# A change to a kernel

A Trainium2 kernel in raw Bass. Each change is traced through the code before it is run; then its result is given, and at the end why.

## The inputs

From the reference program:

~~~python
kernel_name = 'mk_xattn_ffn_d1_seqx_r4_ae4b90'
~~~

The reference program's inputs, by name, type and shape:

~~~text
x: float32 [4, 512, 512]
ctx_512: float32 [4, 512, 128]
L0_xattn_W0: float32 [8, 128, 64]
L0_xattn_a_self0: float32 [8, 64]
L0_xattn_a_neigh0: float32 [8, 64]
L0_xattn_b0: float32 [8, 64]
L0_xattn_W1: float32 [8, 512, 64]
L0_xattn_a_self1: float32 [8, 64]
L0_xattn_a_neigh1: float32 [8, 64]
L0_xattn_b1: float32 [8, 64]
L0_ffn_W1: float32 [2048, 512]
L0_ffn_W2: float32 [512, 2048]
~~~

## The kernel

This version passes the check below. Parts that the changes do not touch are left out, as marked.

~~~python
import concourse.bass as bass
from concourse import mybir
from contextlib import ExitStack
FP32 = mybir.dt.float32
FP16 = mybir.dt.float16
BF16 = mybir.dt.bfloat16
ALU = mybir.AluOpType
ACT = mybir.ActivationFunctionType
AX = mybir.AxisListType
P = 128
G, N, F_IN = 4, 512, 128
H, F_OUT = 8, 64
D = H * F_OUT
FF = 2048
RT = N // P
NT = G * RT
KD = D // P
KF = FF // P
FC = FF // D
HK = KF // 2
# ... lines 21 to 25 left out
ROUND16 = 1536.0
class Chain:
    def __init__(self, eng, sem, base=0):
        self.eng, self.sem, self.base, self.n = eng, sem, base, 0
# ... lines 30 to 32 left out
    def add(self, ins):
        self.n += 1
        ins.then_inc(self.sem, 1)
def general_attention(nc, A, x2, ident, sb, pb, sem):
# ... lines 37 to 40 left out
    hT = sb("gp_hT", [P, KD, N], FP32)
    W = [sb("gp_gat_w0", [P, 1, D], FP32), sb("gp_gat_w1", [P, KD, D], FP32)]
# ... lines 43 to 69 left out
    const_in, x_in, t_out, t_in = sem("g_const_in"), sem("g_x_in"), sem("g_t_out"), sem("g_t_in")
    chain, v_ready, var_ready, rstd_ready, mask_ready = (sem(s) for s in (
        "g_chain", "g_v_ready", "g_var_ready", "g_rstd_ready", "g_mask_ready"))
# ... lines 73 to 80 left out
    with nc.Block() as block:
# ... lines 82 to 106 left out
        def _(pe):
# ... lines 108 to 110 left out
            with pe.Fori(0, G) as g:
                pe.wait_ge(x_in, 32 * g + 32)
                for l in range(2):
                    XT = ctxT if l == 0 else hT
# ... lines 115 to 274 left out
def feed_forward(nc, A, x2, wq, wdeq, ident16, sb, pb, sem):
# ... lines 276 to 292 left out
    hid = sb("gp_hidden", [P, 2, FF], FP32)
    ham = sb("gp_h_absmax", [P, 2, 4], FP32)
# ... lines 295 to 298 left out
    ps_1 = [pb(f"gp_ps_1_{i}", [P, D], FP32) for i in range(2)]
    ps_h = [pb(f"gp_ps_h_{i}", [P, HK * P], FP16) for i in range(2)]
    ps_2 = pb("gp_ps_2", [P, D], FP32)
    half_set, chain, xvar, xrstd, xq, xdq_ready = (sem(s) for s in (
        "f_half_set", "f_chain", "f_xvar", "f_xrstd", "f_xq", "f_xdq"))
    xT, xqT_ready, f1, silu, hq, hT, hqT_a, hqT_b, f2, outr = (sem(s) for s in (
        "f_xT", "f_xqT", "f_f1", "f_silu", "f_hq", "f_hT", "f_hqT_a", "f_hqT_b", "f_f2", "f_out"))
    stored = [sem(f"f_stored{i}") for i in range(2)]
    with nc.Block() as block:
# ... lines 308 to 323 left out
        def _(pe):
# ... lines 325 to 336 left out
            def hidden(n, j, first=False):
                pe.wait_ge(xqT_ready, n + 1)
                for c in range(FC):
                    if not (first and c < 2):
                        pe.wait_ge(silu, FC * n + c - 1)
                    for kc in range(KD):
                        last = nc.tensor.matmul(ps_1[c % 2][:], xqT[:, j, kc, :], w1q[:, kc, c * D:(c + 1) * D],
                                                start=(kc == 0), stop=(kc == KD - 1))
                    last.then_inc(f1, 1)
            def project(n, j, first=False):
# ... lines 347 to 349 left out
                for c in range(HK):
                    last = nc.tensor.transpose(ps_h[0][:, c * P:(c + 1) * P], h16[:, j, c * P:(c + 1) * P], ident16[:])
# ... lines 352 to 354 left out
                for c in range(HK):
                    last = nc.tensor.transpose(ps_h[1][:, c * P:(c + 1) * P],
# ... lines 357 to 361 left out
                for kc in range(KF):
                    if kc == HK:
                        pe.wait_ge(hqT_b, n + 1)
                    last = nc.tensor.matmul(ps_2[:], hqT[:, j, kc, :], w2q[:, kc, :],
# ... lines 366 to 388 left out
        def _(act):
# ... lines 390 to 404 left out
            def copy_hT(n, j):
                act.wait_ge(hT, 2 * n + 1)
                if not (isinstance(n, int) and n < 2):
                    act.wait_ge(f2, n - 1)
                nc.scalar.activation(hqT[:, j, 0:HK].rearrange("p c n -> p (c n)"), ps_h[0][:], ACT.Copy,
                                     bias=-ROUND16).then_inc(hqT_a, 1)
# ... lines 411 to 431 left out
        def _(dve):
            def dequant_x():
                nc.vector.tensor_scalar(xdq[:], xan[:], wdeq[:, 0:1], None, ALU.mult).then_inc(xdq_ready, 1)
            PER_X, PER_T = RT * 4 + 1 + 4, 4
            def prepare_x(g, link):
# ... lines 437 to 449 left out
                for t in range(RT):
                    link.add(nc.vector.tensor_reduce(xam[:, t:t + 1], xc[:, t, :], AX.X, ALU.max,
                                                     apply_absolute_value=True))
# ... lines 453 to 461 left out
                for t in range(RT):
                    qv = q16[:, g % 2, t, :] if isinstance(g, int) else \
                        q16[:, bass.ds(g % 2, 1), t, :].rearrange("p o d -> p (o d)")
                    last = nc.vector.tensor_scalar(qv, xc[:, t, :], xA[:, t:t + 1], ROUND16, ALU.mult, ALU.add)
                last.then_inc(xq, 1)
            def round_h(n, j, link, first=False):
                dve.wait_ge(silu, FC * (n + 1))
                link(nc.vector.tensor_reduce(ham[:, j, 0:1], hid[:, j, :], AX.X, ALU.max, apply_absolute_value=True))
                link(nc.vector.tensor_scalar(ham[:, j, 1:2], ham[:, j, 0:1], QMIN_SCALE, 1.0 / QMAX, ALU.max, ALU.mult))
                link(nc.vector.reciprocal(ham[:, j, 2:3], ham[:, j, 1:2]))
                link(nc.vector.tensor_scalar(ham[:, j, 3:4], ham[:, j, 1:2], wdeq[:, 1:2], None, ALU.mult))
                if not first:
                    dve.wait_ge(hT, 2 * (n - 1))
                nc.vector.tensor_scalar(h16[:, j, :], hid[:, j, :], ham[:, j, 2:3], ROUND16,
                                        ALU.mult, ALU.add).then_inc(hq, 1)
            def copy_hT(n, j, first=False):
                dve.wait_ge(hT, 2 * n + 2)
                if not first:
                    dve.wait_ge(f2, n - 1)
                nc.vector.tensor_scalar(hqT[:, j, HK:KF].rearrange("p c n -> p (c n)"), ps_h[1][:], -ROUND16, None,
                                        ALU.add).then_inc(hqT_b, 1)
            def result(n, j, first=False):
                dve.wait_ge(f2, n + 1)
                if not first:
                    dve.wait_ge(stored[j], 8 * (n - j))
                xv = x2[:, n, :] if isinstance(n, int) else x2[:, bass.ds(n, 1), :].rearrange("p o d -> p (o d)")
                nc.vector.scalar_tensor_tensor(out=res[:, j, :], in0=ps_2[:], scalar=ham[:, j, 3:4], in1=xv,
                                               op0=ALU.mult, op1=ALU.add).then_inc(outr, 1)
# ... lines 490 to 501 left out
            per_g, base = RT * PER_T + PER_X, link.n
# ... lines 503 to 521 left out
def wait(eng, sem, value):
    if not isinstance(value, int) or value > 0:
        eng.wait_ge(sem, value)
# ... lines 525 to 528 left out
def one_neighbour(nc, A, wq, wdeq, ident, ident16, verdict, sb, pb, sem):
    NS = 6
    PC = FF
    X = sb("x_all", [P, NT, D], FP32)
    raw = sb("w_raw", [P, NS, PC], FP32)
    slot = [[0, 1, 2, 3], [4, 5, 0, 1]]
    w16 = sb("w_rounded", [P, 2, PC], FP16)
# ... lines 536 to 538 left out
    ones = sb("ones", [P, P], FP32)
    w0 = sb("w0", [P, D], FP32)
    w1 = sb("w1", [P, KD, D], FP32)
    b0T = sb("b0T", [P, KD], FP32)
# ... lines 543 to 547 left out
    idx = sb("idx", [P, NT, 1], mybir.dt.uint32)
    idx2 = sb("idx2", [P, NT, 1], mybir.dt.uint32)
    cg = sb("ctx_gathered", [P, RT, F_IN], FP32)
    yT = sb("yT", [P, N], FP32)
    E = sb("elu_exp", [P, 2, D], FP32)
    hT = sb("hT", [P, KD, N], FP32)
    gb = sb("gat_out", [P, 2, D], FP32)
    junk = sb("squares", [P, D], FP32)
# ... lines 556 to 565 left out
    xdq = sb("x_dequant", [P, 2, 2], FP32)
    nhalf = sb("neg_half", [P, 2], FP32)
    phalf = sb("half", [P, 64], FP32)
    rest = sb("wait_carrier", [P, 1], FP32)
# ... lines 570 to 575 stand in the diff
    b1h = h16[0:96, 0, 0:2 * D].bitcast(BF16).rearrange("p (k d) -> p k d", k=2)
    hqT = sb("hqT", [P, 2, KF, P], BF16)
    res = sb("result", [P, 2, D], FP32)
    norms = sb("norms", [P, 10], FP32)
    rown = sb("ctx_norms", [P, NT], FP32)
# ... lines 581 to 586 stand in the diff
    slack = sb("slack", [P, 1], FP32)
    a_row, b0_row = raw[0:1, 4, :], raw[0:1, 5, 0:D]
    ps_x = pb("ps_x", [P, D], FP16)
    ps_1 = [pb(f"ps_1_{i}", [P, D], FP32) for i in range(2)]
    ps_h = [pb(f"ps_h_{i}", [P, HK * P], FP16) for i in range(2)]
    ps_2 = pb("ps_2", [P, D], FP32)
    ps_g = [pb(f"ps_g{i}", [P, D], FP32) for i in range(2)]
    idx_dram = nc.dram_tensor("idx_scratch", [NT * P, 1], mybir.dt.uint32)
    idx_v = idx_dram.ap().rearrange("(g p t) o -> p g (t o)", g=G, t=RT)
    ctx_rows = A["ctx"].rearrange("g n f -> (g n) f")
    x_v = A["x"].rearrange("g (p t) d -> p g (t d)", t=RT)
    out_v = A["out"].rearrange("g (p t) d -> p g (t d)", t=RT)
    ff_v = [A["ff1"].rearrange("(c p) f -> p c f", p=P), A["ff2"].rearrange("(c p) d -> p c d", p=P)]
# ... lines 600 to 616 stand in the diff
            def load_x(g):
                sp.dma_start(X[:, g * RT:(g + 1) * RT, :].rearrange("p t d -> p (t d)"), x_v[:, g, :]).then_inc(x_in[g], 16)
            def load_piece(i, c):
                dst, src = raw[:, slot[i][c], :], ff_v[i]
                n = KD if i == 0 else KF
                src = src[:, c * n // KD:(c + 1) * n // KD, :].rearrange("p c f -> p (c f)") if i == 0 else \
                    src[:, c * n // KD:(c + 1) * n // KD, :]
                if i:
                    dst = dst.rearrange("p (c f) -> p c f", f=D)
                sp.dma_start(dst, src).then_inc(ff_in[i][c], 16)
            load_x(0)
            sp.dma_start(w0[:], A["w0"]).then_inc(w0_in, 16)
# ... lines 629 to 644 stand in the diff
            sp.wait_ge(rounded, KD + 2)
            sp.dma_start(a_row, A["a_flat"]).then_inc(row_in, 16)
            sp.dma_start(b0_row, A["b0row"]).then_inc(row_in, 16)
            with sp.Fori(0, G) as g:
                for t in range(RT):
                    j = t % 2
                    sp.wait_ge(outr, RT * g + t + 1)
                    sp.dma_start(out_v[:, bass.ds(g, 1), t * D:(t + 1) * D], res[:, j:j + 1, :]).then_inc(stored[j], 16)
            for j in range(2):
                sp.wait_ge(stored[j], 16 * (NT // 2))
        @block.gpsimd
        def _(pool):
            for n, i in enumerate((ident, ident16)):
                nc.gpsimd.memset(i[:], 0.0).then_inc(id_set, 1)
                pool.wait_ge(id_set, 2 * n + 1)
# ... lines 660 to 681 stand in the diff
            def add_x(n, j):
                pool.wait_ge(g1_done, n + 1)
                x = at(X, n)
                nc.gpsimd.tensor_tensor(x, x, gb[:, j, :], ALU.add).then_inc(x2_done, 1)
            def root(m):
                pool.wait_ge(xvar, m + 1)
                nc.gpsimd.tensor_tensor(xrs[:], xve[:], nhalf[:], ALU.pow).then_inc(xrstd, 1)
            second_places(0)
# ... lines 690 to 705 stand in the diff
            nc.gpsimd.tensor_tensor(rms[:], rms[:], phalf[:, 0:NT], ALU.pow).then_inc(pow2_out, 1)
        @block.tensor
        def _(pe):
# ... lines 709 to 725 stand in the diff
                    if t == 0:
                        pe.wait_ge(h0_done, KD * (g + 1))
                    if t >= 2:
                        pe.wait_ge(g1_done, RT * g + t - 1)
                    ps = ps_g[(t + 1) % 2]
                    nc.tensor.matmul(ps[:], sel[:], b1p[:], start=True, stop=False)
                    for c in range(KD):
                        last = nc.tensor.matmul(ps[:], hT[:, c, t * P:(t + 1) * P], w1[:, c, :],
                                                start=False, stop=(c == KD - 1))
                    last.then_inc(g1_mm, 1)
            def transpose_x(n, i):
                if i % 2 == 0:
                    pe.wait_ge(xq, n // 2 + 1 if isinstance(n, int) else (n - i) // 2 + i // 2 + 1)
                wait(pe, xqT_ready, n)
                for c in range(KD):
                    last = nc.tensor.transpose(ps_x[:, c * P:(c + 1) * P],
                                               q16[:, i // 2, i % 2, c * P:(c + 1) * P], ident16[:])
                last.then_inc(xT, 1)
            w1q = wq[0][:].rearrange("p (c f) -> p c f", c=KD)
# ... lines 745 to 750 stand in the diff
                        last = nc.tensor.matmul(ps_1[c % 2][:], xqT[:, j, kc, :], w1q[:, kc, c * D:(c + 1) * D],
                                                start=(kc == 0), stop=(kc == KD - 1))
                    last.then_inc(f1, 1)
            def transpose_h(n, j):
                pe.wait_ge(hq, n + 1)
                for b, copied in enumerate((hqT_a, hqT_b)):
                    wait(pe, copied, n)
                    for c in range(HK):
                        k = b * HK + c
# ... lines 760 to 813 stand in the diff
                act.wait_ge(ff_in[i][c], 16)
                wait(act, asq_done, KD * i + c)
                nc.scalar.activation(hid[:, 1, :], raw[:, slot[i][c], :], ACT.Abs,
                                     accum_out=wsums[:, i, c:c + 1]).then_inc(asq_done, 1)
            def round_piece(i, c):
                n = KD * i + c
# ... lines 820 to 832 stand in the diff
                    nc.scalar.activation(E[:, (t + 1) % 2, :], ps_g[(t + 1) % 2][:], ACT.Exp).then_inc(e1, 1)
            def squares(g):
                act.wait_ge(x_in[g], 16)
                for t in range(RT):
                    n = RT * g + t
                    wait(act, sq_done, n)
                    nc.scalar.activation(junk[:], X[:, n, :], ACT.Square,
                                         accum_out=sumsq[:, n:n + 1]).then_inc(sq_done, 1)
            def copy_xT(n, j):
                act.wait_ge(xT, n + 1)
                wait(act, f1, FC * (n - 1))
                nc.scalar.activation(xqT[:, j].rearrange("p c n -> p (c n)"), ps_x[:], ACT.Copy,
                                     bias=-ROUND16).then_inc(xqT_ready, 1)
            def silus(n, i):
                if i % 2 == 0:
                    act.wait_ge(xdq_ready, (n - i) // 2 + i // 2 + 1)
                wait(act, hq, n - 1)
                for c in range(FC):
                    act.wait_ge(f1, FC * n + c + 1)
                    nc.scalar.activation(hid[:, i % 2, c * D:(c + 1) * D], ps_1[c % 2][:], ACT.Silu,
                                         scale=xdq[:, i // 2, i % 2:i % 2 + 1]).then_inc(silu, 1)
            def copy_hT(n, j):
                act.wait_ge(hTt, 2 * n + 1)
# ... lines 856 to 905 stand in the diff
                link(nc.vector.max(top[:, n, :], X[:, n, :]))
                link(nc.vector.max_index(place[:, n % 2, :], top[:, n, :], X[:, n, :]))
                nc.vector.tensor_scalar(idx[:, n, :], place[:, n % 2, 0:1], float(N - 1), float(n // RT * N),
                                        ALU.min, ALU.add).then_inc(idx_ready, 1)
            def split_b1():
                dve.wait_ge(b_in, 32)
                link(nc.vector.memset(sel[:], 0.0))
                for k in range(3):
                    last = nc.vector.memset(sel[32 * k:32 * k + 1, :], 1.0)
                last.then_inc(sel_set, 1)
# ... lines 916 to 922 left out
            def weight_scale(i):
                dve.wait_ge(asq_done, KD * (i + 1))
                nc.vector.tensor_reduce(wsum[:, i:i + 1], wsums[:, i, :], AX.X, ALU.add).then_inc(summed, 2)
                dve.wait_ge(wtotal, i + 1)
# ... lines 927 to 945 stand in the diff
                    n = RT * g + t
                    k = (t + 1) % 2
                    dve.wait_ge(e1, n + 1)
                    link(nc.vector.tensor_scalar(E[:, k, :], E[:, k, :], 1.0, -1.0, ALU.min, ALU.add))
                    wait(dve, x2_done, n - 1)
                    nc.vector.tensor_tensor(gb[:, t % 2, :], ps_g[k][:], E[:, k, :], ALU.max).then_inc(g1_done, 1)
            def statistics(g, q):
                dve.wait_ge(x2_done, RT * g + 2 * q + 2)
                for t in range(2):
                    link.add(nc.vector.bn_stats(xst[:, t, :], at(X, RT * g + 2 * q + t)))
                dve.wait_ge(chain, link.base + link.n)
# ... lines 957 to 959 left out
                dve.wait_ge(chain, link.base + link.n)
# ... lines 961 to 964 left out
                dve.wait_ge(chain, link.base + link.n)
                link(nc.vector.tensor_reduce(xam[:], xc[:], AX.X, ALU.max, apply_absolute_value=True))
            def round_x(g, q):
                dve.wait_ge(xrstd, 2 * g + q + 1)
                link(nc.vector.tensor_tensor(xan[:], xam[:], xrs[:], ALU.mult))
                link(nc.vector.tensor_scalar(xan[:], xan[:], QMIN_SCALE, 1.0 / QMAX, ALU.max, ALU.mult))
                link(nc.vector.reciprocal(xiv[:], xan[:]))
                link(nc.vector.tensor_tensor(xA[:], xiv[:], xrs[:], ALU.mult))
                wait(dve, silu, FC * (RT * (g - 1) + 2 * q + 2))
                nc.vector.tensor_scalar(xdq[:, q, :], xan[:], wdeq[:, 0:1], None, ALU.mult).then_inc(xdq_ready, 1)
                for t in range(2):
                    last = nc.vector.tensor_scalar(q16[:, q, t, :], xc[:, t, :], xA[:, t:t + 1], ROUND16,
# ... lines 977 to 984 stand in the diff
                wait(dve, hTt, 2 * (n - 1))
                nc.vector.tensor_scalar(h16[:, j, :], hid[:, j, :], ham[:, j, 2:3], ROUND16,
                                        ALU.mult, ALU.add).then_inc(hq, 1)
            def copy_hT(n, j):
                dve.wait_ge(hTt, 2 * n + 2)
                wait(dve, f2, n - 1)
                nc.vector.tensor_scalar(hqT[:, j, HK:KF].rearrange("p c n -> p (c n)"), ps_h[1][:], -ROUND16, None,
                                        ALU.add).then_inc(hqT_b, 1)
            def result(n, j):
                dve.wait_ge(chain, link.base + link.n)
                dve.wait_ge(f2, n + 1)
# ... lines 996 to 1026 stand in the diff
                dve.wait_ge(n_mm, 1)
                link.add(nc.vector.memset(sq0[:, 10:16], 0.0))
                link.add(nc.vector.memset(sq0[:, 48:64], 0.0))
                link.add(nc.vector.tensor_reduce(sq0[:, 0:1], ps_g[1][0:1, 0:P], AX.X, ALU.max))
                link(nc.vector.tensor_copy(sq0[:, 2:10], ps_g[0][0:1, 1:9]))
                link.add(nc.vector.tensor_copy(sq0[:, 10:11], ps_g[0][0:1, 0:1]))
                link(nc.vector.tensor_scalar(rms[:], sumsq[:], 1.0 / N, EPS, ALU.mult, ALU.add))
                dve.sem_inc(pow_in, 1)
                dve.sem_inc(pow2_in, 1)
            def bound_rest():
# ... lines 1037 to 1047 left out
                nc.vector.tensor_scalar(small[:, 8:9], small[:, 6:7], 2.1 / -MASK_VAL, 256.0 / -MASK_VAL,
                                        ALU.mult, ALU.add).then_inc(c_ready, 1)
            def row_slack():
                dve.wait_ge(c_mm, 1)
                dve.wait_ge(pow2_out, 1)
# ... lines 1053 to 1056 left out
                link(nc.vector.scalar_tensor_tensor(out=far[:, 0, :], in0=rms[:], scalar=bnd[:], in1=far[:, 0, :],
                                                    op0=ALU.mult, op1=ALU.add))
                link(nc.vector.tensor_tensor(far[:, 1, :], top[:, :, 0], top[:, :, 1], ALU.subtract))
                link(nc.vector.tensor_tensor(far[:, 1, :], far[:, 1, :], far[:, 0, :], ALU.subtract))
                nc.vector.tensor_reduce(slack[:], far[:, 1, :], AX.X, ALU.min).then_inc(v_in, 1)
            link = Chain(dve, chain)
            link.add(nc.vector.memset(ones[:], 1.0))
            dve.wait_ge(chain, link.n)
            dve.sem_inc(ones_set, 1)
            dve.wait_ge(x_in[0], 16)
# ... lines 1067 to 1107 stand in the diff
        def scope(c):
            return (lambda n, s, d: c.enter_context(nc.sbuf_tensor(n, s, d)),
                    lambda n, s, d: c.enter_context(nc.psum_tensor(n, s, d)),
                    lambda n: c.enter_context(nc.semaphore(n)))
        sb, pb, sem = scope(ctx)
        ident = sb("ident", [P, P], FP32)
        ident16 = sb("ident16", [P, P], FP16)
        verdict = sb("verdict", [1, 1], mybir.dt.int32)
        wq = [sb("w1q", [P, KD * FF], BF16), sb("w2q", [P, KF * D], BF16)]
        wdeq = sb("w_dequant", [P, 2], FP32)
# ... lines 1118 to 1154 left out
~~~

## The check

Each version is built for the chip and then run in the instruction-level simulator with its race detector on. The run must end, and the outputs must be finite and agree with the reference within bounds. A version can fail by a data race, a semaphore race, a deadlock, NaN or inf, wrong values, a read of memory that it has not written, or a refusal by the build. The simulator fills memory that was never written with NaN and refuses most reads of bytes that still belong to an earlier tile.

## Change 1, to the kernel above

~~~diff
--- before.py
+++ after.py
@@ -570,6 +570,7 @@
     q16 = sb("x_rounded", [P, 2, 2, D], FP16)
     xqT = sb("xqT", [P, 2, KD, P], BF16)
     hid = sb("hidden", [P, 2, FF], FP32)
+    hmx = sb("h_chunk_max", [P, FC], FP32)
     ham = sb("h_absmax", [P, 2, 4], FP32)
     h16 = sb("h_rounded", [P, 2, FF], FP16)
     b1r = hid[0:96, 0, 0:2 * D].rearrange("p (k d) -> p k d", k=2)
@@ -581,6 +582,7 @@
     sq0 = sb("squared_row", [1, 64], FP32)
     rt0 = sb("root_row", [1, 64], FP32)
     small = sb("small", [1, 16], FP32)
+    warm = sb("warm", [1, 2], FP32)
     bnd = sb("bound", [P, 1], FP32)
     rms = sb("rms", [P, NT], FP32)
     far = sb("far", [P, 2, NT], FP32)
@@ -600,17 +602,24 @@
     names = ("id_set ones_set sel_set half_set chain summed wtotal scaled rounded clipped wq_done idx_ready "
              "b1_ready yT_mm yT_cp h0_mm e0 h0_done g1_mm e1 g1_done sq_done x2_done xvar xrstd xq xdq_ready "
              "xT xqT_ready f1 silu hq hTt hqT_a hqT_b f2 outr asq_done norm_sq norm_ready n_mm pow_in pow_out "
-             "c_ready c_mm v_in v_mm verdict_ready pow2_in pow2_out").split()
+             "c_ready warmed c_mm v_in v_mm verdict_ready pow2_in pow2_out").split()
     S = {n: sem("s_" + n) for n in names}
     (id_set, ones_set, sel_set, half_set, chain, summed, wtotal, scaled, rounded, clipped, wq_done, idx_ready,
      b1_ready, yT_mm, yT_cp, h0_mm, e0, h0_done, g1_mm, e1, g1_done, sq_done, x2_done, xvar, xrstd, xq, xdq_ready,
      xT, xqT_ready, f1, silu, hq, hTt, hqT_a, hqT_b, f2, outr, asq_done, norm_sq, norm_ready, n_mm, pow_in, pow_out,
-     c_ready, c_mm, v_in, v_mm, verdict_ready, pow2_in, pow2_out) = (S[n] for n in names)
+     c_ready, warmed, c_mm, v_in, v_mm, verdict_ready, pow2_in, pow2_out) = (S[n] for n in names)
     x_in = [sem(f"s_x_in{g}") for g in range(G)]
     ff_in = [[sem(f"s_ff_in{i}_{c}") for c in range(KD)] for i in range(2)]
     w0_in, w1_in, b_in, ctx_in, row_in = (sem(f"s_{n}") for n in ("w0_in", "w1_in", "b_in", "ctx_in", "row_in"))
-    idx_out, idx2_in, cg_in = (sem(f"s_{n}") for n in ("idx_out", "idx2_in", "cg_in"))
+    idx_out, cg_in = [sem("s_idx_out0"), sem("s_idx_out")], sem("s_cg_in")
+    idx2_in = [sem(f"s_idx2_in{t}") for t in range(RT)]
     stored = [sem(f"s_stored{i}") for i in range(2)]
+    def store_places(eng, g):
+        eng.dma_start(idx_v[:, g, :], idx[:, g * RT:(g + 1) * RT, :].rearrange("p t o -> p (t o)")).then_inc(idx_out[min(g, 1)], 16)
+    def first_banks(g):
+        if isinstance(g, int) and g < 2:
+            return ps_1[0], [ps_g[1], ps_1[1], ps_g[0], ps_1[0]]
+        return ps_g[0], [ps_g[1], ps_g[0], ps_g[1], ps_g[0]]
     with nc.Block() as block:
         @block.sync
         def _(sp):
@@ -629,16 +638,20 @@
             sp.dma_start(b0T[:], A["b0T"]).then_inc(b_in, 16)
             sp.dma_start(b1[:], A["b"][1].partition_broadcast(96)).then_inc(b_in, 16)
             load_x(1)
+            sp.wait_ge(x_in[0], 16)
             sp.dma_start(w1[:], A["w1"].rearrange("(c p) d -> p c d", p=P)).then_inc(w1_in, 16)
-            for c in range(KD):
-                load_piece(0, c)
+            sp.wait_ge(w1_in, 16)
             load_x(2)
-            for c in range(2):
-                load_piece(1, c)
+            sp.wait_ge(x_in[2], 16)
             load_x(3)
-            for c in range(2, KD):
-                sp.wait_ge(rounded, c - 1)
-                load_piece(1, c)
+            sp.wait_ge(x_in[3], 16)
+            pieces = [(i, c) for i in range(2) for c in range(KD)]
+            for n, (i, c) in enumerate(pieces):
+                if n >= 2:
+                    sp.wait_ge(ff_in[pieces[n - 2][0]][pieces[n - 2][1]], 16)
+                if (i, c) >= (1, 2):
+                    sp.wait_ge(rounded, c - 1)
+                load_piece(i, c)
             sp.wait_ge(rounded, 3)
             sp.dma_start(raw[:, 2, :].rearrange("p (t f) -> p t f", f=F_IN),
                          A["ctx"].rearrange("g (t p) f -> p (g t) f", p=P)).then_inc(ctx_in, 16)
@@ -660,22 +673,25 @@
                 nc.gpsimd.affine_select(out=i[:], in_=i[:], compare_op=ALU.not_equal, fill=1.0, base=0,
                                         pattern=[[-1, P]], channel_multiplier=1).then_inc(id_set, 1)
             nc.gpsimd.memset(nhalf[:], -0.5)
+            nc.gpsimd.memset(warm[:], 0.0).then_inc(id_set, 1)
             nc.gpsimd.memset(phalf[:], 0.5).then_inc(half_set, 1)
             pool.wait_ge(half_set, 1)
             def second_places(g):
-                pool.wait_ge(idx_ready, RT * (g + 1))
-                pool.dma_start(idx_v[:, g, :], idx[:, g * RT:(g + 1) * RT, :].rearrange("p t o -> p (t o)")
-                               ).then_inc(idx_out, 16)
-                pool.wait_ge(idx_out, 16 * (g + 1))
+                if g:
+                    pool.wait_ge(idx_ready, RT * (g + 1))
+                    store_places(pool, g)
+                    pool.wait_ge(idx_out[1], 16 * g)
+                else:
+                    pool.wait_ge(idx_out[0], 16)
                 for t in range(RT):
                     n = RT * g + t
                     nc.gpsimd.indirect_dma_start(
                         out=idx2[:, n, :], out_offset=None, in_=idx_dram.ap(),
-                        in_offset=bass.IndirectOffsetOnAxis(ap=idx[:, n, :], axis=0)).then_inc(idx2_in, 16)
+                        in_offset=bass.IndirectOffsetOnAxis(ap=idx[:, n, :], axis=0)).then_inc(idx2_in[t], 16)
             def gather(g):
-                pool.wait_ge(idx2_in, 16 * RT * (g + 1))
                 wait(pool, yT_mm, g)
                 for t in range(RT):
+                    pool.wait_ge(idx2_in[t], 16 * (g + 1))
                     nc.gpsimd.indirect_dma_start(
                         out=cg[:, t, :], out_offset=None, in_=ctx_rows,
                         in_offset=bass.IndirectOffsetOnAxis(ap=idx2[:, RT * g + t, :], axis=0)).then_inc(cg_in, 16)
@@ -690,16 +706,22 @@
             gather(0)
             second_places(1)
             gather(1)
-            for g in range(G):
+            for g in range(2):
                 for t in range(RT):
                     add_x(RT * g + t, t % 2)
-                    if t % 2:
-                        root(2 * g + t // 2)
-                if g == 0:
-                    second_places(2)
-                    second_places(3)
-                if g + 2 < G:
-                    gather(g + 2)
+                    if g == 0 and t % 2:
+                        root(t // 2)
+            second_places(2)
+            gather(2)
+            second_places(3)
+            for g in range(1, G):
+                for q in range(2):
+                    root(2 * g + q)
+                if g == 1:
+                    gather(3)
+                if g + 1 < G:
+                    for t in range(RT):
+                        add_x(RT * (g + 1) + t, t % 2)
             pool.wait_ge(pow_in, 1)
             nc.gpsimd.tensor_tensor(rt0[:], sq0[:], phalf[0:1, :], ALU.pow).then_inc(pow_out, 1)
             pool.wait_ge(pow2_in, 1)
@@ -709,17 +731,23 @@
             def weight_total(i):
                 pe.wait_ge(summed, 2 * i + 2)
                 nc.tensor.matmul(ps_2[:, i:i + 1], ones[:], wsum[:, i:i + 1], start=True, stop=True).then_inc(wtotal, 1)
-            def gat_first(g):
-                wait(pe, g1_done, RT * g)
+            def gat_transpose(g):
+                if not (isinstance(g, int) and g < 2):
+                    pe.wait_ge(g1_done, RT * g)
                 pe.wait_ge(cg_in, 16 * RT * (g + 1))
                 for t in range(RT):
-                    last = nc.tensor.transpose(ps_g[0][:, t * P:(t + 1) * P], cg[:, t, :], ident[:])
+                    last = nc.tensor.transpose(first_banks(g)[0][:, t * P:(t + 1) * P], cg[:, t, :], ident[:])
                 last.then_inc(yT_mm, 1)
-                pe.wait_ge(yT_cp, g + 1)
-                for c in range(KD):
-                    if c >= 2:
+            def gat_first(g, pieces=range(KD)):
+                early = isinstance(g, int) and g < 2
+                for c in pieces:
+                    if c == 0:
+                        pe.wait_ge(yT_cp, g + 1)
+                    if early and c in (0, 2):
+                        wait(pe, g1_done, RT * g - 1 + c // 2)
+                    if not early and c >= 2:
                         pe.wait_ge(h0_done, KD * g + c - 1)
-                    nc.tensor.matmul(ps_g[(c + 1) % 2][:], w0[:, c * P:(c + 1) * P], yT[:],
+                    nc.tensor.matmul(first_banks(g)[1][c][:], w0[:, c * P:(c + 1) * P], yT[:],
                                      start=True, stop=True).then_inc(h0_mm, 1)
             def gat_second(g, tiles):
                 for t in tiles:
@@ -745,6 +773,8 @@
             w2q = wq[1][:].rearrange("p (c d) -> p c d", c=KF)
             def hidden(n, j):
                 pe.wait_ge(xqT_ready, n + 1)
+                if isinstance(n, int) and n == 0:
+                    pe.wait_ge(h0_done, KD * 2)
                 for c in range(FC):
                     wait(pe, silu, FC * n + c - 1)
                     for kc in range(KD):
@@ -760,54 +790,77 @@
                         last = nc.tensor.transpose(ps_h[b][:, c * P:(c + 1) * P], h16[:, j, k * P:(k + 1) * P],
                                                    ident16[:])
                     last.then_inc(hTt, 1)
-            def project(n, j):
-                wait(pe, outr, n)
-                pe.wait_ge(hqT_a, n + 1)
-                for kc in range(KF):
-                    if kc == HK:
-                        pe.wait_ge(hqT_b, n + 1)
+            def project(n, j, part):
+                if part == 0:
+                    wait(pe, outr, n)
+                pe.wait_ge((hqT_a, hqT_b)[part], n + 1)
+                for kc in range(part * HK, (part + 1) * HK):
                     last = nc.tensor.matmul(ps_2[:], hqT[:, j, kc, :], w2q[:, kc, :],
                                             start=(kc == 0), stop=(kc == KF - 1))
-                last.then_inc(f2, 1)
-            def body(g, final=False):
+                if part == 1:
+                    last.then_inc(f2, 1)
+            def body(g, gat=True, final=False):
                 for i in range(RT):
                     n = RT * g + i
+                    transpose_h(n, i % 2)
                     if not (final and i == RT - 1):
                         hidden(n + 1, (i + 1) % 2)
-                    if not final and i < 2:
-                        if i == 0:
-                            gat_first(g + 1)
-                        gat_second(g + 1, (2 * i, 2 * i + 1))
-                    transpose_h(n, i % 2)
+                    if gat and i == 0:
+                        gat_transpose(g + 1)
+                    project(n, i % 2, 0)
+                    if gat and i == 0:
+                        gat_first(g + 1, (0, 1))
+                    if final and i == RT - 1:
+                        slack_row()
+                    project(n, i % 2, 1)
+                    if gat and i == 0:
+                        gat_first(g + 1, (2, 3))
+                    if gat and i in (1, 2):
+                        gat_second(g + 1, (2 * i - 2,))
                     if not (final and i >= 2):
                         transpose_x(n + 2, (i + 2) % RT)
-                    project(n, i % 2)
+                    if gat and i in (1, 2):
+                        gat_second(g + 1, (2 * i - 1,))
+                    if final and i == 1:
+                        norm_sums()
+                    if final and i == 2:
+                        spread_bound()
+            def norm_sums():
+                pe.wait_ge(norm_ready, 1)
+                nc.tensor.matmul(ps_g[0][0:1, 0:9], ones[:, 0:1], norms[:, 1:10], start=True, stop=True)
+                nc.tensor.transpose(ps_g[1][0:1, 0:P], norms[:, 0:1], ident[:]).then_inc(n_mm, 1)
+            def spread_bound():
+                pe.wait_ge(c_ready, 1)
+                nc.tensor.matmul(ps_g[0][:, 16:17], ones[0:1, :], small[0:1, 8:9], start=True, stop=True).then_inc(c_mm, 1)
+            def slack_row():
+                pe.wait_ge(v_in, 1)
+                nc.tensor.transpose(ps_g[1][0:1, 0:P], slack[:], ident[:]).then_inc(v_mm, 1)
             pe.wait_ge(id_set, 4)
             pe.wait_ge(ones_set, 1)
             pe.wait_ge(w0_in, 16)
+            gat_transpose(0)
             gat_first(0)
             pe.wait_ge(w1_in, 16)
             pe.wait_ge(sel_set, 1)
             pe.wait_ge(b1_ready, 1)
-            gat_second(0, range(RT))
+            gat_second(0, (0, 1, 2))
+            gat_transpose(1)
+            gat_second(0, (3,))
+            gat_first(1)
+            gat_second(1, (0,))
             weight_total(0)
+            gat_second(1, (1, 2))
             transpose_x(0, 0)
+            gat_second(1, (3,))
             transpose_x(1, 1)
             pe.wait_ge(wq_done, KD)
             hidden(0, 0)
             weight_total(1)
             pe.wait_ge(scaled, 2)
-            body(0)
+            body(0, gat=False)
             with pe.Fori(1, G - 1) as g:
                 body(g)
-            pe.wait_ge(norm_ready, 1)
-            nc.tensor.matmul(ps_g[0][0:1, 0:9], ones[:, 0:1], norms[:, 1:10], start=True, stop=True)
-            nc.tensor.transpose(ps_g[1][0:1, 0:P], norms[:, 0:1], ident[:]).then_inc(n_mm, 1)
-            pe.wait_ge(c_ready, 1)
-            nc.tensor.matmul(ps_g[0][:, 16:17], ones[0:1, :], small[0:1, 8:9], start=True, stop=True).then_inc(c_mm, 1)
-            body(G - 1, final=True)
-            pe.wait_ge(v_in, 1)
-            nc.tensor.transpose(ps_g[1][0:1, 0:P], slack[:], ident[:]).then_inc(v_mm, 1)
+            body(G - 1, gat=False, final=True)
         @block.scalar
         def _(act):
             def sum_piece(i, c):
@@ -820,13 +873,22 @@
                 wait(act, wq_done, n - 1)
                 nc.scalar.activation(w16[:, c % 2, :], raw[:, slot[i][c], :], ACT.Copy, scale=wscale[:, i:i + 1],
                                      bias=ROUND16).then_inc(rounded, 1)
+            def copy_yT(g):
+                act.wait_ge(yT_mm, g + 1)
+                wait(act, h0_mm, KD * g)
+                nc.scalar.copy(yT[:], first_banks(g)[0][:]).then_inc(yT_cp, 1)
             def gat_first(g):
-                act.wait_ge(yT_mm, g + 1)
-                nc.scalar.copy(yT[:], ps_g[0][:]).then_inc(yT_cp, 1)
                 for c in range(KD):
                     act.wait_ge(h0_mm, KD * g + c + 1)
-                    nc.scalar.activation(E[:, (c + 1) % 2, :], ps_g[(c + 1) % 2][:], ACT.Exp,
+                    if isinstance(g, int) and g < 2:
+                        if c >= 2:
+                            act.wait_ge(h0_done, KD * g + c - 1)
+                        else:
+                            wait(act, g1_done, RT * g - 1 + c if g else 0)
+                    nc.scalar.activation(E[:, (c + 1) % 2, :], first_banks(g)[1][c][:], ACT.Exp,
                                          bias=b0T[:, c:c + 1]).then_inc(e0, 1)
+            def warm_silu():
+                nc.scalar.activation(warm[0:1, 1:2], warm[0:1, 0:1], ACT.Silu).then_inc(warmed, 1)
             def gat_second(g, tiles):
                 for t in tiles:
                     act.wait_ge(g1_mm, RT * g + t + 1)
@@ -856,50 +918,76 @@
                 wait(act, f2, n - 1)
                 nc.scalar.activation(hqT[:, j, 0:HK].rearrange("p c n -> p (c n)"), ps_h[0][:], ACT.Copy,
                                      bias=-ROUND16).then_inc(hqT_a, 1)
-            def body(g, final=False):
+            def body(g, gat=True, final=False, between=()):
                 for i in range(RT):
                     n = RT * g + i
+                    copy_hT(n, i % 2)
                     if not (final and i == RT - 1):
                         silus(n + 1, (i + 1) % RT)
-                    if not final and i < 2:
-                        if i == 0:
-                            gat_first(g + 1)
-                        gat_second(g + 1, (2 * i, 2 * i + 1))
-                    copy_hT(n, i % 2)
+                    if gat and i == 0:
+                        copy_yT(g + 1)
+                        gat_first(g + 1)
+                    if gat and i in (1, 2):
+                        gat_second(g + 1, (2 * i - 2,))
                     if not (final and i >= 2):
                         copy_xT(n + 2, i % 2)
+                    if gat and i in (1, 2):
+                        gat_second(g + 1, (2 * i - 1,))
+                    if gat and i < 3:
+                        act.wait_ge(warmed, 3 * (g - 1) + i + 1)
+                        warm_silu()
+                    if i < len(between):
+                        between[i]()
+            def square_ctx():
+                act.wait_ge(ctx_in, 16)
+                nc.scalar.activation(raw[:, 3, :], raw[:, 2, :], ACT.Square).then_inc(norm_sq, 1)
+                nc.scalar.activation(junk[:], w0[:], ACT.Square, accum_out=norms[:, 1:2]).then_inc(norm_sq, 1)
+                nc.scalar.activation(raw[:, 0, :], w1[:].rearrange("p c d -> p (c d)"), ACT.Square).then_inc(norm_sq, 1)
+            def square_rows():
+                act.wait_ge(row_in, 32)
+                nc.scalar.activation(raw[0:1, 1, :], a_row, ACT.Square).then_inc(norm_sq, 1)
+                act.wait_ge(norm_sq, 4)
+                nc.scalar.activation(junk[0:1, :], b0_row, ACT.Square, accum_out=sq0[:, 1:2]).then_inc(norm_sq, 1)
+            act.wait_ge(id_set, 5)
+            warm_silu()
+            squares(0)
+            act.wait_ge(idx_ready, RT)
+            store_places(act, 0)
+            squares(1)
+            squares(2)
+            squares(3)
             act.wait_ge(b_in, 32)
-            squares(0)
+            copy_yT(0)
             gat_first(0)
             for t in range(RT):
+                gat_second(0, (t,))
+                if t == 2:
+                    copy_yT(1)
                 sum_piece(0, t)
-                gat_second(0, (t,))
+            gat_first(1)
+            gat_second(1, (0,))
             act.wait_ge(scaled, 1)
-            for c in range(KD):
-                round_piece(0, c)
-            squares(1)
+            round_piece(0, 0)
+            gat_second(1, (1,))
+            round_piece(0, 1)
+            gat_second(1, (2,))
             copy_xT(0, 0)
+            round_piece(0, 2)
+            gat_second(1, (3,))
             copy_xT(1, 1)
+            round_piece(0, 3)
+            for c in range(2):
+                sum_piece(1, c)
             silus(0, 0)
-            for c in range(KD):
+            for c in range(2, KD):
                 sum_piece(1, c)
             act.wait_ge(scaled, 2)
             for c in range(KD):
                 round_piece(1, c)
-            squares(2)
-            squares(3)
-            body(0)
-            act.wait_ge(ctx_in, 16)
-            nc.scalar.activation(raw[:, 3, :], raw[:, 2, :], ACT.Square).then_inc(norm_sq, 1)
-            nc.scalar.activation(junk[:], w0[:], ACT.Square, accum_out=norms[:, 1:2]).then_inc(norm_sq, 1)
-            nc.scalar.activation(raw[:, 0, :], w1[:].rearrange("p c d -> p (c d)"), ACT.Square).then_inc(norm_sq, 1)
-            act.wait_ge(row_in, 32)
-            nc.scalar.activation(raw[0:1, 1, :], a_row, ACT.Square).then_inc(norm_sq, 1)
-            act.wait_ge(norm_sq, 4)
-            nc.scalar.activation(junk[0:1, :], b0_row, ACT.Square, accum_out=sq0[:, 1:2]).then_inc(norm_sq, 1)
+            body(0, gat=False)
             with act.Fori(1, G - 1) as g:
                 body(g)
-            body(G - 1, final=True)
+            body(G - 1, gat=False, final=True, between=(square_ctx, square_rows))
         @block.vector
         def _(dve):
             def index(n):
@@ -927,19 +1015,19 @@
                 link(nc.vector.tensor_scalar(wdeq[:, i:i + 1], ps_2[:, i:i + 1], 1.0 / (D * FF), QMIN_SCALE,
                                              ALU.mult, ALU.max))
                 nc.vector.reciprocal(wscale[:, i:i + 1], wdeq[:, i:i + 1]).then_inc(scaled, 1)
-            def clip_pieces(i):
-                for c in range(KD):
-                    dve.wait_ge(rounded, KD * i + c + 1)
-                    link(nc.vector.tensor_scalar(w16[:, c % 2, :], w16[:, c % 2, :], ROUND16 - 1, ROUND16 + 1,
-                                                 ALU.max, ALU.min))
-                    nc.vector.tensor_scalar(wq[i][:, c * PC:(c + 1) * PC], w16[:, c % 2, :], -ROUND16, None,
-                                            ALU.add).then_inc(wq_done, 1)
+            def clip_piece(i, c):
+                dve.wait_ge(rounded, KD * i + c + 1)
+                link(nc.vector.tensor_scalar(w16[:, c % 2, :], w16[:, c % 2, :], ROUND16 - 1, ROUND16 + 1,
+                                             ALU.max, ALU.min))
+                nc.vector.tensor_scalar(wq[i][:, c * PC:(c + 1) * PC], w16[:, c % 2, :], -ROUND16, None,
+                                        ALU.add).then_inc(wq_done, 1)
             def gat_first(g):
                 for c in range(KD):
                     k = (c + 1) % 2
+                    ps = first_banks(g)[1][c]
                     dve.wait_ge(e0, KD * g + c + 1)
                     link(nc.vector.tensor_scalar(E[:, k, :], E[:, k, :], 1.0, -1.0, ALU.min, ALU.add))
-                    nc.vector.scalar_tensor_tensor(out=hT[:, c, :], in0=ps_g[k][:], scalar=b0T[:, c:c + 1],
+                    nc.vector.scalar_tensor_tensor(out=hT[:, c, :], in0=ps[:], scalar=b0T[:, c:c + 1],
                                                    in1=E[:, k, :], op0=ALU.add, op1=ALU.max).then_inc(h0_done, 1)
             def gat_second(g, tiles):
                 for t in tiles:
@@ -977,8 +1065,12 @@
                                                    ALU.mult, ALU.add)
                 last.then_inc(xq, 1)
             def round_h(n, j):
-                dve.wait_ge(silu, FC * (n + 1))
-                link(nc.vector.tensor_reduce(ham[:, j, 0:1], hid[:, j, :], AX.X, ALU.max, apply_absolute_value=True))
+                for c in range(FC):
+                    dve.wait_ge(silu, FC * n + c + 1)
+                    link.add(nc.vector.tensor_reduce(hmx[:, c:c + 1], hid[:, j, c * D:(c + 1) * D], AX.X, ALU.max,
+                                                     apply_absolute_value=True))
+                dve.wait_ge(chain, link.base + link.n)
+                link(nc.vector.tensor_reduce(ham[:, j, 0:1], hmx[:], AX.X, ALU.max))
                 link(nc.vector.tensor_scalar(ham[:, j, 1:2], ham[:, j, 0:1], QMIN_SCALE, 1.0 / QMAX, ALU.max, ALU.mult))
                 link(nc.vector.reciprocal(ham[:, j, 2:3], ham[:, j, 1:2]))
                 link.add(nc.vector.tensor_scalar(ham[:, j, 3:4], ham[:, j, 1:2], wdeq[:, 1:2], None, ALU.mult))
@@ -996,31 +1088,38 @@
                 wait(dve, stored[j], 8 * (n - j))
                 nc.vector.scalar_tensor_tensor(out=res[:, j, :], in0=ps_2[:], scalar=ham[:, j, 3:4], in1=at(X, n),
                                                op0=ALU.mult, op1=ALU.add).then_inc(outr, 1)
-            def body(g, final=False, between=()):
-                between = list(between)
+            def body(g, gat=True, final=False, between=()):
                 for i in range(RT):
                     n = RT * g + i
-                    round_h(n, i % 2)
                     if not (isinstance(n, int) and n == 0):
                         result(n - 1, (i - 1) % 2)
-                    if not final:
-                        if i == 0:
-                            gat_first(g + 1)
-                        if i < 2:
-                            gat_second(g + 1, (2 * i, 2 * i + 1))
-                        if i in (1, 2):
-                            statistics(g + 1, i - 1)
                     copy_hT(n, i % 2)
-                    if not final and i in (1, 2):
-                        round_x(g + 1, i - 1)
-                    if between:
-                        between.pop(0)()
+                    if i == 0:
+                        round_x(g, 1)
+                    if not (final and i == RT - 1):
+                        round_h(n + 1, (i + 1) % 2)
+                    if gat and i == 0:
+                        gat_first(g + 1)
+                    if not final and i == 2:
+                        statistics(g + 1, 0)
+                    if gat and i in (1, 2):
+                        gat_second(g + 1, (2 * i - 2,))
+                    if not final and i == 2:
+                        round_x(g + 1, 0)
+                    if gat and i in (1, 2):
+                        gat_second(g + 1, (2 * i - 1,))
+                    if not final and i == 3:
+                        statistics(g + 1, 1)
+                    if i < len(between):
+                        between[i]()
             def norm_squares():
-                dve.wait_ge(norm_sq, 5)
+                dve.wait_ge(norm_sq, 3)
                 link(nc.vector.tensor_reduce(rown[:], raw[:, 3, :].rearrange("p (t f) -> p t f", f=F_IN), AX.X, ALU.add))
                 link.add(nc.vector.tensor_reduce(norms[:, 0:1], rown[:], AX.X, ALU.max))
                 link.add(nc.vector.tensor_reduce(norms[:, 2:10], raw[:, 0, :].rearrange("p (c h o) -> p h c o", c=KD, o=F_OUT),
                                                  AX.XY, ALU.add))
+            def row_squares():
+                dve.wait_ge(norm_sq, 5)
                 link(nc.vector.tensor_reduce(sq0[:, 16:48], raw[0:1, 1, :].rearrange("p (a o) -> p a o", o=F_OUT), AX.X, ALU.add))
                 dve.sem_inc(norm_ready, 1)
             def bound():
@@ -1067,41 +1166,49 @@
             for t in range(RT):
                 index(t)
             split_b1()
-            dve.wait_ge(x_in[1], 16)
-            for t in range(RT):
-                index(RT + t)
+            for g in (1, 2):
+                dve.wait_ge(x_in[g], 16)
+                for t in range(RT):
+                    index(RT * g + t)
             dve.wait_ge(w0_in, 16)
             gat_first(0)
-            gat_second(0, (0, 1))
-            gat_second(0, (2, 3))
+            dve.wait_ge(x_in[3], 16)
+            for t in range(RT):
+                gat_second(0, (t,))
+                index(RT * 3 + t)
+            gat_first(1)
             weight_scale(0)
             statistics(0, 0)
+            gat_second(1, (0,))
             round_x(0, 0)
+            clip_piece(0, 0)
+            gat_second(1, (1,))
+            clip_piece(0, 1)
+            gat_second(1, (2,))
             statistics(0, 1)
-            round_x(0, 1)
-            clip_pieces(0)
-            for g in range(2, G):
-                dve.wait_ge(x_in[g], 16)
-                for t in range(RT):
-                    index(RT * g + t)
+            clip_piece(0, 2)
+            gat_second(1, (3,))
+            clip_piece(0, 3)
+            round_h(0, 0)
             weight_scale(1)
-            clip_pieces(1)
-            body(0)
-            norm_squares()
+            for c in range(KD):
+                clip_piece(1, c)
+            body(0, gat=False)
             base = link.n
-            per_g = RT * 4 + KD + RT + 2 * (2 + 1 + 2 + 2 + 1) + 2 * 4
+            per_g = RT * (FC + 4) + KD + RT + 2 * (2 + 1 + 2 + 2 + 1) + 2 * 4
             with dve.Fori(1, G - 1) as g:
                 link = Chain(dve, chain, base + (g - 1) * per_g)
                 body(g)
                 assert link.n == per_g, (link.n, per_g)
             link = Chain(dve, chain, base + (G - 2) * per_g)
-            bound()
-            bound_rest()
-            body(G - 1, final=True, between=[row_slack])
-            result(NT - 1, (NT - 1) % 2)
+            def bounds():
+                bound()
+                bound_rest()
+            body(G - 1, gat=False, final=True, between=(norm_squares, row_squares, bounds, row_slack))
             dve.wait_ge(v_mm, 1)
             link(nc.vector.tensor_reduce(small[:, 9:10], ps_g[1][0:1, 0:P], AX.X, ALU.min))
             nc.vector.tensor_scalar(verdict[:], small[:, 9:10], 0.0, None, ALU.is_gt).then_inc(verdict_ready, 1)
+            result(NT - 1, (NT - 1) % 2)
             dve.wait_ge(verdict_ready, 1)
 def attention_and_feed_forward(nc, A):
     with ExitStack() as ctx:
~~~

### Trace

1. Hunks in order.
- New `hmx` [P,4] and `warm` [1,2]; new semaphore `warmed`.
- `idx_out` is split in two, `idx2_in` in four; `store_places` and `first_banks` (banks ps_1, ps_g) are added.
- SP: the loads are paced by `x_in`, `w1_in`, `ff_in`.
- Pool: `warm` memset on `id_set`; store of group 0 moves to ACT; per-t waits in `gather`; `add_x`/`root` order changed.
- PE: `gat_transpose` split off, groups 0 and 1 done before the loop, `project` in halves, norm work moved into the last body.
- ACT: `copy_yT`, `warm_silu`, new prologue and body order.
- DVE: `clip_piece`, chunked `round_h`, new body and prologue order, `per_g` changed.

2. SP. Piece n waits for piece n-2. (1,2) goes to slot 0 after `rounded` 1, and (1,3) to slot 1 after `rounded` 2. ctx goes to slot 2 after 3; the rows go to slots 4 and 5 after 6. Every overwritten slot has been rounded. x_in[3] depends only on earlier DMAs, so ACT's four `squares` can finish. Closed.

3. Index path. ACT waits `idx_ready` 4, then stores group 0; Pool waits `idx_out[0]` 16. Later groups wait `idx_out[1]` at 16, 32, 48, one store each. Can a store of group g+1 meet the indirect reads of idx_dram for g? `gather(g)` waits `idx2_in[t]` at 16*(g+1) for all t before the next `second_places`. Closed by that line, which also gives each semaphore one DMA in flight.

4. `warmed`. The first `warm_silu` gives 1. Trip g=1 waits 1, 2, 3 and leaves 4; g=2 waits 4, 5, 6. `warm[0:1,0:1]` is written by the fifth `id_set` increment, and ACT waits 5. Closed.

5. PSUM of the early groups. `first_banks(0)` puts yT in ps_1[0] and products in ps_g[1], ps_1[1], ps_g[0], ps_1[0]. Product c=3 overwrites yT's bank only after `yT_cp` 1, waited at c=0. For g=1, c=0 waits `g1_done` 3 and c=2 waits 4, freeing ps_g[1] (tile 2) and ps_g[0] (tile 3). `hidden(0,0)` waits `h0_done` 8 before using ps_1. Closed.

6. Pool against DVE in the new prologue. Pool after `gather(1)`: `for g in range(2)`, each t `add_x(RT * g + t, t % 2)`, then `if g == 0 and t % 2: root(t // 2)`. Issue order: add_x(0), add_x(1), root(0), add_x(2), add_x(3), root(1), add_x(4), and so on. `root(m)` starts with `pool.wait_ge(xvar, m + 1)`, so root(1) needs xvar 2.
DVE after `gat_first(1)`: weight_scale(0), statistics(0,0), gat_second(1,(0,)), round_x(0,0), clip_piece(0,0), gat_second(1,(1,)), clip_piece(0,1), gat_second(1,(2,)), statistics(0,1).
`gat_second` holds `wait(dve, x2_done, n - 1)` with n = RT*g+t.

7. Trip by trip. statistics(0,0) waits x2_done 2: add_x(0) and add_x(1) give it. xvar becomes 1, and root(0) passes. gat_second(1,(0,)) has n=4 and waits x2_done 3: add_x(2) gives it. gat_second(1,(1,)) has n=5 and waits 4: add_x(3) gives it. Pool now sits in root(1) for xvar 2. gat_second(1,(2,)) has n=6 and waits x2_done 5. The fifth increment is add_x(4), behind root(1) on Pool's own queue. xvar 2 is due from statistics(0,1), behind gat_second(1,(2,)) on DVE.

8. Can something else open this cycle? `x2_done` is incremented only in `add_x`. The xvar increment stands in left-out lines of `statistics`; its count is fixed by use: `root` is called with 2g+q, once per statistics(g,q), and `round_x` waits `xrstd` 2g+q+1, so statistics m supplies xvar m+1. Could the DVE wait be skipped? `wait` drops only values not above 0, and 5 is kept. The wait is also needed, since gb[:,0] for n=6 still holds the rows add_x(4) must read. In the earlier order statistics(0,1) preceded group 1's tiles, so the cycle did not exist. Both engines stop for ever.

9. Effect on the others. ACT needs `scaled` 1, which is given, then goes on to gat_second(1,(2,)): e1 can be issued, but tile 3 on PE waits `g1_done` 6, available from n=5. `hidden(0,0)` needs wq_done 4 and clip_piece(0,2) is never reached. Nothing there frees DVE or Pool.

10. Remaining places. `per_g`: the old RT*4 becomes RT*(FC+4), since `round_h` replaces one reduction by four plus one. That matches. In the DVE prologue `round_h(0, 0)` now stands before `weight_scale(1)`, and it contains `ham[:, j, 3:4], ham[:, j, 1:2], wdeq[:, 1:2]`. The visible writer of wdeq[:,1:2] is weight_scale(1), which writes `wdeq[:, i:i + 1]`. So this reads a column not yet written, and result(0) would use it. An initialisation in left-out lines cannot be excluded. It lies after the block of step 7 on DVE's queue and is never reached.

11. Weighing. The wait cycle holds on every schedule: DVE waits x2_done 5, held back by Pool's root(1), which waits xvar 2, held back by DVE. It comes before the unwritten wdeq read of step 10, which would otherwise bring NaN or an uninitialised read. The forecast is a deadlock in the prologue.

Verdict before the run: it deadlocks (chance of passing: 3 in 100).

### Result

The version deadlocked.

~~~text
DeadlockException: Deadlock detected!
simulate(): machine quiescent with 24 timeline(s) still parked — deadlock:
  core 0 I-1403: parked on SemWait { wait: SyncWait { sync_type: semaphore, id: 129, ant_name: Some("s_f1"), wait_mode: sem_ge_imm, wait_value: Some(1), wait_reg: None }, receive_overhead_ns: 8 }
  core 0 I-1949: parked on SemWait { wait: SyncWait { sync_type: semaphore, id: 122, ant_name: Some("s_x2_done"), wait_mode: sem_ge_imm, wait_value: Some(5), wait_reg: None }, receive_overhead_ns: 7 }
[cut]
~~~

## Trying a fix

Step 7 found it: `s_x2_done` at 5 is DVE before tile 6, and `s_f1` at 1 is ACT in `silus(0, 0)` downstream. The same slip holds `add_x(11)` before `root(4)` on Pool, against `round_x(2, 0)` before tile 11; step 10's `wdeq` order is mended too.

~~~diff
--- before.py
+++ after.py
@@ -715,7 +715,7 @@
             gather(2)
             second_places(3)
+            root(2)
             for g in range(1, G):
-                for q in range(2):
-                    root(2 * g + q)
+                root(2 * g + 1)
                 if g == 1:
                     gather(3)
@@ -723,4 +723,6 @@
                     for t in range(RT):
                         add_x(RT * (g + 1) + t, t % 2)
+                        if t == 1:
+                            root(2 * (g + 1))
             pool.wait_ge(pow_in, 1)
             nc.gpsimd.tensor_tensor(rt0[:], sq0[:], phalf[0:1, :], ALU.pow).then_inc(pow_out, 1)
@@ -1185,11 +1187,11 @@
             gat_second(1, (1,))
             clip_piece(0, 1)
+            statistics(0, 1)
             gat_second(1, (2,))
-            statistics(0, 1)
             clip_piece(0, 2)
             gat_second(1, (3,))
             clip_piece(0, 3)
+            weight_scale(1)
             round_h(0, 0)
-            weight_scale(1)
             for c in range(KD):
                 clip_piece(1, c)
~~~

`statistics(0, 1)` needs only `x2_done` 4, so `root(1)` passes and `add_x(4)` follows. `root(4)` and `root(6)` now run after the second add of their group, which is all that the statistics need. `weight_scale(1)` needs `silus(0, 0)`, not `round_h(0, 0)`, so the swap makes no cycle. Chain counts stay. A race or a cycle resting on left-out lines remains the main risk. Chance of passing: 82 in 100.

The patched version passed the check.

The pass confirms that the three hunks together leave neither a deadlock nor a reported read of unwritten memory; the patched version was not run on a chip. It cures the cycle. No hunk ran alone, so the second cycle and the `wdeq` order are argued from code only. Some of the change's new order is given up: `statistics(0, 1)` no longer follows tile 6, `round_h(0, 0)` now waits behind `weight_scale(1)`, and `root(4)` and `root(6)` again follow the second add of their group. No further place shows.

## Why change 1 failed

The deciding rule is that a blocking wait holds everything behind it on its engine. The code shows the two orders, and the Trainium skill (PSUM — Partial Sum Buffer) gives VectorE and GpSimdE strict FIFO queues.

Before the change, `statistics(0, 1)` stood ahead of group 1's tiles, and in each later group the first `root` followed the second `add_x`.

A chip would hang too: the skill lists unsatisfiable semaphore waits as a cause.

The trace in hindsight. The forecast was right. Steps 6 and 7 decided it, and the printed wait is the one they name.

Step 8 rests on a left-out line for the xvar increment; the counts of `root` and `round_x` support it, and the result agrees.

Step 9 foresaw PE held before `hidden(0, 0)`, which the parked ACT wait bears out. The trace did not set Pool's later order beside DVE's Fori loop, where the second cycle lies.

The separate fault that step 10 names was not reached in the failing run. The patched version does not have it: `weight_scale(1)` now writes wdeq[:,1:2] before `round_h(0, 0)` reads it, and the total of `per_g` stays the same.

To carry over. When a change reorders work on an engine that exchanges waits with another in-order queue, write both issue orders side by side and check each blocking wait against what stands behind it on the other queue, in the prologue and in a steady loop trip.
